# A change to a kernel

A Trainium2 kernel in Tile for eight cores. Each change is traced through the code before it is run; then its result is given, and at the end why.

## The reference

~~~python
import numpy as np
import jax
import jax.numpy as jnp
def _softmax(x, axis=-1):
    return jax.nn.softmax(x, axis=axis)
def _gelu(x):
    return jax.nn.gelu(x, approximate=True)
def _silu(x):
    return jax.nn.silu(x)
def _sigmoid(x):
    return jax.nn.sigmoid(x)
def _layernorm(x, axis=-1, eps=1e-05):
    m = jnp.mean(x, axis=axis, keepdims=True)
    v = jnp.var(x, axis=axis, keepdims=True)
    return (x - m) / jnp.sqrt(v + eps)
def _scatter_add(tgt, idx, src, axis=0):
    return tgt.at[idx].add(src)
def _segment_sum(src, seg, n):
    return jax.ops.segment_sum(src, seg, n)
kernel_name = 'mk_macaron_d1_jaxref_r4_12f82f'
def setup_float32(seed: int=0):
    np.random.seed(seed)
    _w = jnp.asarray
    def _L0_attn_setup():
        import jax, jax.numpy as jnp
        import numpy as np
        import math
        B, T, E, H = (4, 512, 256, 16)
        D = E // H
        rng = jax.random.key(0)
        k1, k2, k3, k4, k5 = jax.random.split(rng, 5)
        scale_w = 1.0 / math.sqrt(E)
        return {'query': jax.random.normal(k1, (B, T, E), jnp.float32), 'key': jax.random.normal(k2, (B, T, E), jnp.float32), 'value': jax.random.normal(k3, (B, T, E), jnp.float32), 'in_proj_weight': jax.random.normal(k4, (3 * E, E), jnp.float32) * scale_w, 'out_proj_weight': jax.random.normal(k5, (E, E), jnp.float32) * scale_w}
    _L0_attn_in = _L0_attn_setup()
    def _L0_ffn_setup():
        import jax, jax.numpy as jnp
        import numpy as np
        E = 8
        K = 2
        D = 256
        B, N = (4, 1024)
        DC = 128
        key = jax.random.key(0)
        ks = jax.random.split(key, 6)
        x = jax.random.normal(ks[0], (B, N, D), jnp.float32)
        cond = jax.random.normal(ks[1], (B, N, DC), jnp.float32)
        mask = jnp.ones((B, N), jnp.float32)
        W_shared = jax.random.normal(ks[2], (D, D), jnp.float32) * 0.02
        W_expert = jax.random.normal(ks[3], (D, D), jnp.float32) * 0.02
        W_gate = jax.random.normal(ks[4], (D, E - 1), jnp.float32) * 0.02
        bias = jnp.zeros((D,), jnp.float32)
        return dict(x=x, cond=cond, mask=mask, W_shared=W_shared, W_expert=W_expert, W_gate=W_gate, bias=bias)
    _L0_ffn_in = _L0_ffn_setup()
    _d = {'L0_attn_query': _L0_attn_in['query'], 'L0_attn_key': _L0_attn_in['key'], 'L0_attn_value': _L0_attn_in['value'], 'L0_attn_in_proj_weight': _L0_attn_in['in_proj_weight'], 'L0_attn_out_proj_weight': _L0_attn_in['out_proj_weight'], 'L0_ffn_cond': _L0_ffn_in['cond'], 'L0_ffn_mask': _L0_ffn_in['mask'], 'L0_ffn_W_shared': _L0_ffn_in['W_shared'], 'L0_ffn_W_expert': _L0_ffn_in['W_expert'], 'L0_ffn_W_gate': _L0_ffn_in['W_gate'], 'L0_ffn_bias': _L0_ffn_in['bias']}
    _x0 = _d['L0_attn_query']
    _d['L0_attn_query'] = jax.random.normal(jax.random.fold_in(jax.random.key(0), 1), (8, 1024, 256), dtype=_x0.dtype)
    del _x0
    return _d
def reference_float32(L0_attn_query, L0_attn_key, L0_attn_value, L0_attn_in_proj_weight, L0_attn_out_proj_weight, L0_ffn_cond, L0_ffn_mask, L0_ffn_W_shared, L0_ffn_W_expert, L0_ffn_W_gate, L0_ffn_bias):
    def _L0_attn_ref(query, key, value, in_proj_weight, out_proj_weight):
        import jax, jax.numpy as jnp
        import numpy as np
        import math
        B, T, E, H = (4, 512, 256, 16)
        D = E // H
        b, t, e = query.shape
        qkv = jnp.einsum('bte,fe->btf', query, in_proj_weight).reshape(b, t, 3, H, D)
        q = jnp.transpose(qkv[:, :, 0], (0, 2, 1, 3))
        k = jnp.transpose(qkv[:, :, 1], (0, 2, 1, 3))
        v = jnp.transpose(qkv[:, :, 2], (0, 2, 1, 3))
        q = q / math.sqrt(D)
        scores = jnp.einsum('bhqd,bhkd->bhqk', q, k)
        pos = jnp.arange(t)
        causal = pos[:, None] >= pos[None, :]
        scores = jnp.where(causal[None, None], scores, jnp.float32(-jnp.inf))
        attn = jax.nn.softmax(scores, axis=-1)
        out = jnp.einsum('bhqk,bhkd->bhqd', attn, v)
        out = jnp.transpose(out, (0, 2, 1, 3)).reshape(b, t, e)
        out = jnp.einsum('bte,fe->btf', out, out_proj_weight)
        return out
    def _L0_ffn_ref(x, cond, mask, W_shared, W_expert, W_gate, bias):
        import jax, jax.numpy as jnp
        import numpy as np
        E = 8
        K = 2
        D = 256
        B, N = (4, 1024)
        DC = 128
        b, n, d = x.shape
        T = b * n
        xf = x.reshape(T, d)
        scores = jax.nn.softmax(xf @ W_gate, axis=-1)
        expert_weights, _ = jax.lax.top_k(scores, K)
        expert_weights = expert_weights / expert_weights.sum(-1, keepdims=True)
        expert_indices = (jnp.arange(T * K) % E).reshape(T, K)
        te = expert_indices.reshape(-1)
        w = expert_weights.reshape(-1)
        capacity = K * T // E
        order = jnp.argsort(te, stable=True)
        sorted_e = te[order]
        hist = jnp.bincount(te, length=E)
        starts = jnp.concatenate([jnp.zeros((1,), hist.dtype), jnp.cumsum(hist)[:-1]])
        pos = jnp.arange(T * K) - starts[sorted_e]
        valid = pos < capacity
        dest = jnp.where(valid, sorted_e * capacity + pos, E * capacity)
        tok = order // K
        gathered = jnp.zeros((E * capacity + 1, d), x.dtype).at[dest].set(xf[tok])
        gathered = gathered[:-1]
        y = gathered @ W_expert.T
        contrib = w[order][:, None] * y[jnp.minimum(dest, E * capacity - 1)]
        moe_out = jnp.zeros((T, d), x.dtype).at[tok].add(jnp.where(valid[:, None], contrib, 0.0))
        shared = xf @ W_shared.T
        out = (shared + moe_out + bias).reshape(b, n, d)
        return out
    x = L0_attn_query
    x = x + 0.5 * _L0_ffn_ref(_layernorm(x, axis=-1), L0_ffn_cond, L0_ffn_mask, L0_ffn_W_shared, L0_ffn_W_expert, L0_ffn_W_gate, L0_ffn_bias)
    x = x + _L0_attn_ref(_layernorm(x, axis=-1), L0_attn_key, L0_attn_value, L0_attn_in_proj_weight, L0_attn_out_proj_weight)
    x = x + 0.5 * _L0_ffn_ref(_layernorm(x, axis=-1), L0_ffn_cond, L0_ffn_mask, L0_ffn_W_shared, L0_ffn_W_expert, L0_ffn_W_gate, L0_ffn_bias)
    return x
_drawn_inputs = setup_float32
def setup_float32(seed=0):
    import zlib
    import numpy as np
    out = dict(_drawn_inputs(seed))
    spreads = {'L0_ffn_bias': (0.0, 0.1)}
    factors = {}
    for name, (base, spread) in spreads.items():
        noise = np.random.default_rng([zlib.crc32(name.encode()), seed]).standard_normal(out[name].shape)
        drawn = base * np.exp(spread * noise) if base else spread * noise
        out[name] = jnp.asarray(drawn.astype(out[name].dtype))
    for name, factor in factors.items():
        out[name] = (out[name] * factor).astype(out[name].dtype)
    return out
def setup_inputs():
    return {k: jnp.asarray(v).astype(jnp.bfloat16) for k, v in setup_float32(0).items()}
def reference(**inputs):
    out = reference_float32(**{k: v.astype(jnp.float32) for k, v in inputs.items()})
    return jax.tree.map(lambda v: v.astype(jnp.bfloat16), out)
~~~

## The kernel

This version passes the check below.

~~~python
from concourse import mybir
import concourse.bass as bass
F32 = mybir.dt.float32
BF = mybir.dt.bfloat16
I32 = mybir.dt.int32
U16 = mybir.dt.uint16
ALU = mybir.AluOpType
ACTF = mybir.ActivationFunctionType
AX = mybir.AxisListType
PE = mybir.EngineType.PE
LIMIT = 64.0
SCALE = 0.25
EPS = 1e-5
NT = 8
H = 16
VW = 17
CHECK_AFTER = 5
EARLY = 16
O_BANK = 6
def input_shard_spec():
    return {"L0_attn_query": (("core_a", "core_b", "hbm"), None, None)}
def kernel(tc, ins, outs):
    nc = tc.nc
    x_in = ins["L0_attn_query"]
    out = outs[0]
    with (
        tc.sbuf_pool(name="const", bufs=1) as cp,
        tc.sbuf_pool(name="work", bufs=3) as wp,
        tc.sbuf_pool(name="probs", bufs=12) as pp,
        tc.psum_pool(name="psum", bufs=1) as psp,
    ):
        x_sb = cp.tile([128, NT, 256], BF, name="x_sb")
        xv = x_in[0].rearrange("(t p) e -> p t e", p=128)
        xT = cp.tile([128, 2, NT * 128], BF, name="xT")
        wsT = cp.tile([128, 2, 256], BF, name="wsT")
        weT = cp.tile([128, 2, 256], BF, name="weT")
        wiT = cp.tile([128, 2, 768], BF, name="wiT")
        woT = cp.tile([128, 2, 256], BF, name="woT")
        hb = cp.tile([128, 256], BF, name="hb")
        nc.scalar.dma_start(out=x_sb[:, 0:2, :], in_=xv[:, 0:2, :])
        nc.sync.dma_start_transpose(out=wsT[:], in_=ins["L0_ffn_W_shared"][:, :])
        nc.sync.dma_start_transpose(out=weT[:], in_=ins["L0_ffn_W_expert"][:, :])
        nc.scalar.dma_start(out=hb[:], in_=ins["L0_ffn_bias"].rearrange("(o e) -> o e", o=1).to_broadcast([128, 256]))
        nc.scalar.dma_start(out=x_sb[:, 2:8, :], in_=xv[:, 2:8, :])
        nc.sync.dma_start_transpose(out=wiT[:], in_=ins["L0_attn_in_proj_weight"][:, :])
        nc.sync.dma_start_transpose(out=xT[:, :, 256:1024], in_=x_in[0, 256:1024, :])
        nc.sync.dma_start_transpose(out=woT[:], in_=ins["L0_attn_out_proj_weight"][:, :])
        ident = cp.tile([128, 128], BF, name="ident")
        cofs = cp.tile([128, 128], BF, name="cofs")
        cdia = cp.tile([128, 128], BF, name="cdia")
        nhalf = cp.tile([128, NT], F32, name="nhalf")
        hmask = cp.tile([128, 8], F32, name="hmask")
        parm = cp.tile([128, 2], F32, name="parm")
        pmask = cp.tile([128, 2, 128], BF, name="pmask")
        ones = cp.tile([128, 128], F32, name="ones")
        hb2 = cp.tile([128, 256], BF, name="hb2")
        zz = cp.tile([128, 256], BF, name="zz")
        def constants():
            nc.vector.memset(zz[:], 0.0)
            nc.vector.memset(ident[:], 1.0)
            nc.vector.memset(hmask[:], 1.0)
            nc.vector.memset(cofs[:], -1.0 / 256)
            nc.vector.memset(nhalf[:], -0.5)
            nc.gpsimd.affine_select(out=ident[:], in_=ident[:], pattern=[[-1, 128]], compare_op=ALU.is_equal,
                                    fill=0.0, base=0, channel_multiplier=1)
            nc.gpsimd.affine_select(out=hmask[:], in_=hmask[:], pattern=[[-16, 8]], compare_op=ALU.is_ge,
                                    fill=0.0, base=0, channel_multiplier=1)
            nc.gpsimd.affine_select(out=hmask[:], in_=hmask[:], pattern=[[16, 8]], compare_op=ALU.is_ge,
                                    fill=0.0, base=15, channel_multiplier=-1)
            nc.vector.tensor_tensor(out=cdia[:], in0=ident[:], in1=cofs[:], op=ALU.add)
            nc.vector.tensor_reduce(out=parm[:], in_=hmask[:].rearrange("p (g r) -> p r g", r=2), axis=AX.X, op=ALU.add)
            nc.vector.memset(pmask[:], 1.0)
            for r in range(2):
                nc.vector.tensor_scalar(out=pmask[:, r], in0=pmask[:, r], scalar1=parm[:, r:r + 1], scalar2=None, op0=ALU.mult)
            nc.vector.memset(v_sb[:, :, :, 16:17], 1.0)
            nc.gpsimd.memset(vd[:], 0.0)
        qkT = cp.tile([128, 4, NT * 128], BF, name="qkT")
        qm = cp.tile([128, 2, 2, NT * 128], BF, name="qm")
        v_sb = cp.tile([128, NT, H, VW], BF, name="v_sb")
        vd = cp.tile([128, NT, H // 2, 2, VW], BF, name="vd")
        mabs = cp.tile([128, 4, 128], BF, name="mabs")
        wcT = cp.tile([128, 2, 256], BF, name="wcT")
        ps = psp.tile([128, 8, 512], F32, name="ps")
        o = ps[:, O_BANK, 0:H * VW].rearrange("p (h d) -> p h d", d=VW)
        def warm(k, first=False):
            for r in range(k):
                nc.tensor.matmul(ps[:, O_BANK, 272:512], lhsT=zz[:, 0:128], rhs=zz[:, 0:240], start=(first and r == 0), stop=True,
                                 skip_group_check=True)
        banks = [4, 5, 7]
        turn = [0]
        def scratch(dims, dtype, bank=None):
            if bank is None:
                turn[0] += 1
                bank = banks[turn[0] % len(banks)]
            ap = ps[:, bank, :]
            if dtype == BF:
                ap = ap.bitcast(BF)
            ap = ap[:, 0:dims[0] * (dims[1] if len(dims) > 1 else 1)]
            return ap.rearrange("p (a b) -> p a b", a=dims[0]) if len(dims) > 1 else ap
        def evac(out_ap, in_ap, eng):
            if eng == "s":
                nc.scalar.copy(out_ap, in_ap)
            else:
                nc.vector.tensor_copy(out_ap, in_ap)
        def stats(src, name, bufs=None, half=False):
            st = wp.tile([128, 6], F32, name="st" + name, bufs=bufs)
            mv = wp.tile([128, 2], F32, name="mv" + name, bufs=bufs)
            rs = wp.tile([128, 1], F32, name="rs" + name, bufs=bufs)
            nc.vector.bn_stats(out=st[:], in_=src)
            nc.vector.bn_aggr(out=mv[:], in_=st[:])
            nc.vector.tensor_scalar(out=rs[:], in0=mv[:, 1:2], scalar1=EPS, scalar2=4.0 if half else 1.0, op0=ALU.add, op1=ALU.mult)
            nc.gpsimd.tensor_tensor(out=rs[:], in0=rs[:], in1=nhalf[:, 0:1], op=ALU.pow)
            return mv, rs
        def transposed(src, name, eng, bank=None):
            p = scratch((2, 128), BF, bank)
            for ec in range(2):
                nc.tensor.transpose(p[:, ec, :], src[:, ec * 128:(ec + 1) * 128], ident[:])
            xt = wp.tile([128, 2, 128], BF, name="xt" + name)
            evac(xt[:], p, eng)
            return xt
        def residual(src, name, bufs=None):
            xb = wp.tile([128, 256], F32, name="xb" + name, bufs=bufs)
            nc.gpsimd.tensor_tensor(out=xb[:], in0=src, in1=hb2[:], op=ALU.add)
            return xb
        def ffn_mm(lhs, rs, xb, dst, name, bank=None):
            p = scratch((256,), F32, bank)
            for ec in range(2):
                nc.tensor.matmul(p, lhsT=lhs(ec), rhs=wcT[:, ec, :], start=(ec == 0), stop=(ec == 1))
            nc.vector.scalar_tensor_tensor(out=dst, in0=p, scalar=rs, in1=xb[:], op0=ALU.mult, op1=ALU.add)
        x1_all = cp.tile([128, NT, 256], BF, name="x1_all")
        x1 = [x1_all[:, t, :] for t in range(NT)]
        on_all = cp.tile([128, NT, 256], BF, name="on_all")
        on = [on_all[:, t, :] for t in range(NT)]
        live = {}
        def centre(w, first):
            if first:
                live["pc"] = [scratch((256,), F32) for _ in range(2)]
            for ec in range(2):
                for k in range(2):
                    nc.tensor.matmul(live["pc"][ec], lhsT=(cdia if k == ec else cofs)[:], rhs=w[:, k, :],
                                     start=(first and k == 0), stop=(not first and k == 1), skip_group_check=True)
            if not first:
                nc.scalar.copy(wcT[:, 0], live["pc"][0])
                nc.vector.tensor_copy(wcT[:, 1], live["pc"][1])
        mva = cp.tile([128, NT, 2], F32, name="mva")
        rsa = cp.tile([128, NT, 1], F32, name="rsa")
        def a0(t):
            st = wp.tile([128, 6], F32, name="sta")
            nc.vector.bn_stats(out=st[:], in_=x_sb[:, t, :])
            nc.vector.bn_aggr(out=mva[:, t, :], in_=st[:])
        def a0p(t):
            st = wp.tile([128, 6], F32, name="sta")
            return [lambda: nc.vector.bn_stats(out=st[:], in_=x_sb[:, t, :]),
                    lambda: nc.vector.bn_aggr(out=mva[:, t, :], in_=st[:])]
        def stats_mixed(t, fill):
            st = wp.tile([128, 6], F32, name="stb")
            mv = wp.tile([128, 2], F32, name="mvb")
            rs = wp.tile([128, 1], F32, name="rsb")
            fill = list(fill) + [lambda: None] * 2
            nc.vector.bn_stats(out=st[:], in_=x1[t])
            fill[0]()
            nc.vector.bn_aggr(out=mv[:], in_=st[:])
            fill[1]()
            nc.vector.tensor_scalar(out=rs[:], in0=mv[:, 1:2], scalar1=EPS, scalar2=None, op0=ALU.add)
            for fn in fill[2:]:
                fn()
            nc.gpsimd.tensor_tensor(out=rs[:], in0=rs[:], in1=nhalf[:, 0:1], op=ALU.pow)
            live["b", t] = mv, rs
        def a0s(t, passes=(0, 1)):
            junk = wp.tile([128, 256], BF, name="junk")
            if 0 in passes:
                nc.scalar.activation(out=junk[:], in_=x_sb[:, t, :], func=ACTF.Copy, scale=-1.0 / 256, accum_out=mva[:, t, 0:1])
            if 1 in passes:
                nc.scalar.activation(out=junk[:], in_=x_sb[:, t, :], func=ACTF.Square, bias=mva[:, t, 0:1], accum_out=mva[:, t, 1:2])
        def a1(t0, t1, sums=False):
            s1, s2, o1, o2 = (4.0 / 256, 4 * EPS, ALU.mult, ALU.add) if sums else (EPS, 4.0, ALU.add, ALU.mult)
            nc.vector.tensor_scalar(out=rsa[:, t0:t1], in0=mva[:, t0:t1, 1:2], scalar1=s1, scalar2=s2, op0=o1, op1=o2)
            nc.gpsimd.tensor_tensor(out=rsa[:, t0:t1, 0], in0=rsa[:, t0:t1, 0], in1=nhalf[:, t0:t1], op=ALU.pow)
        def ax(t):
            live["a", t] = rsa[:, t, :], residual(x_sb[:, t, :], "a", 6)
        def a2(t, split=False, bank=None):
            rs, xb = live.pop(("a", t))
            xt = live.pop(("xT", t), None)
            ffn_mm(lambda ec: xt[:, ec, :] if xt is not None else xT[:, ec, t * 128:(t + 1) * 128], rs, xb, x1[t], "a", bank)
            if not split:
                a2b(t)
        def a2b(t):
            live["b", t] = stats(x1[t], "b")
        def a3(t):
            mv, rs = live.pop(("b", t))
            xn = wp.tile([128, 256], BF, name="xn")
            nc.vector.tensor_scalar(out=xn[:], in0=x1[t], scalar1=mv[:, 0:1], scalar2=rs[:], op0=ALU.subtract, op1=ALU.mult)
            live["n", t] = xn
        def b1(t, bank=None):
            live["nT", t] = transposed(live.pop(("n", t)), "b", "s", bank)
        def project(t, qk, p):
            xt = live["nT", t]
            for c in range(2):
                for ec in range(2):
                    nc.tensor.matmul(p[:, c, :], lhsT=wiT[:, ec, (2 * qk + c) * 128:(2 * qk + c + 1) * 128],
                                     rhs=xt[:, ec, :], start=(ec == 0), stop=(ec == 1), skip_group_check=True)
            return p
        def bq(t, bank=None):
            sl = slice(t * 128, (t + 1) * 128)
            p = project(t, 0, scratch((2, 128), F32, bank))
            if t == 0:
                for r in range(2):
                    nc.scalar.activation(out=qm[:, :, r, sl], in_=p, func=ACTF.Copy, scale=parm[:, r:r + 1])
                return p
            nc.vector.tensor_copy(qkT[:, 0:2, sl], p)
            for r in range(2):
                nc.vector.tensor_scalar(out=qm[:, :, r, sl], in0=qkT[:, 0:2, sl], scalar1=parm[:, r:r + 1], scalar2=None, op0=ALU.mult)
        def bk(t, eng="v", p=None):
            evac(qkT[:, 2:4, t * 128:(t + 1) * 128], project(t, 1, scratch((2, 128), F32) if p is None else p), eng)
        def b3(t, eng="v", pv=None, before=None):
            xt = live.pop(("nT", t))
            pv = scratch((256,), F32) if pv is None else pv
            for ec in range(2):
                nc.tensor.matmul(pv, lhsT=xt[:, ec, :], rhs=wiT[:, ec, 512:768], start=(ec == 0), stop=(ec == 1), skip_group_check=True)
            if before:
                before()
            evac(v_sb[:, t, :, 0:16], pv.rearrange("p (h d) -> p h d", d=16), eng)
            if t:
                pairs_of_v = v_sb[0:64, t].rearrange("p (u r) d -> p u r d", r=2)
                for r in range(2):
                    nc.sync.dma_start(out=vd[64 * r:64 * r + 64, t, :, r, :], in_=pairs_of_v[:, :, r, :])
        def b4(t):
            sl = slice(t * 128, (t + 1) * 128)
            if t == 0:
                nc.vector.tensor_scalar(out=mabs[:].bitcast(U16), in0=qkT[:, :, sl].bitcast(U16), scalar1=0x7FFF, scalar2=None,
                                        op0=ALU.bitwise_and)
            else:
                ab = wp.tile([128, 4, 128], BF, name="ab")
                nc.vector.tensor_scalar(out=ab[:].bitcast(U16), in0=qkT[:, :, sl].bitcast(U16), scalar1=0x7FFF, scalar2=None,
                                        op0=ALU.bitwise_and)
                nc.vector.tensor_tensor(out=mabs[:], in0=mabs[:], in1=ab[:], op=ALU.max)
        safe = cp.tile([128, 1], I32, name="safe")
        def normalise(dst):
            rl = wp.tile([128, H, 1], F32, name="rl")
            return [lambda: nc.vector.reciprocal(rl[:], o[:, :, 16:17]),
                    lambda: nc.vector.tensor_tensor(out=dst.rearrange("p (h d) -> p h d", d=16), in0=o[:, :, 0:16],
                                                    in1=rl[:].to_broadcast([128, H, 16]), op=ALU.mult)]
        def key_tiles(i):
            if i <= 1:
                return list(range(i + 1))
            if i == NT - 1:
                return [0, i] + list(range(1, i))
            return list(range(i - 1)) + [i, i - 1]
        chunks = [(i, j, h) for i in range(NT) for j in key_tiles(i) for h in range(2)]
        probs = {}
        pairs = {}
        def scores(ns, split=False):
            for n in ns:
                pairs[n] = n % 2 if n < EARLY else (n - EARLY + 2) % 3
            def mm(c, n, g2, out_ap, k0, kn, rhs, col):
                i, j, h = chunks[n]
                g = 2 * h + g2
                nc.tensor.matmul(out_ap, lhsT=qkT[32 * g:32 * g + 32, 2 + c, j * 128 + k0:j * 128 + k0 + kn], rhs=rhs,
                                 start=True, stop=True, tile_position=(32 * g, col), skip_group_check=True)
            def each():
                for c in range(2):
                    for n in ns:
                        for g2 in range(2):
                            g = 2 * chunks[n][2] + g2
                            yield c, n, g2, 2 * pairs[n] + g2, slice(32 * g, 32 * g + 32), chunks[n][0] * 128
            if not trimmed(ns[0]):
                for c, n, g2, b, rows, q0 in each():
                    mm(c, n, g2, ps[:, b, c * 256:(c + 1) * 256], 0, 128, qm[rows, c, :, q0:q0 + 128], 0)
            else:
                for c, n, g2, b, rows, q0 in each():
                    mm(c, n, g2, ps[:, b, c * 192:c * 192 + 128], 0, 128, qm[rows, c, :, q0 + 64:q0 + 128], 0)
                for c, n, g2, b, rows, q0 in each():
                    for r in range(2):
                        mm(c, n, g2, ps[64 * r:64 * r + 64, b, c * 192 + 128:c * 192 + 192], 0, 64, qm[rows, c, r, q0:q0 + 64], 64 * r)
            if not split:
                for n in ns:
                    expo(n)
                    mask(n)
        def trimmed(n):
            i, j, h = chunks[n]
            return j == i and i > 0
        def expo(n):
            pt = pp.tile([128, 8, 128], BF, name="pt")
            w = 384 if trimmed(n) else 512
            flat = pt[:].rearrange("p e q -> p (e q)")[:, 0:2 * w]
            nc.scalar.activation(out=flat.rearrange("p (b x) -> p b x", b=2), in_=ps[:, 2 * pairs[n]:2 * pairs[n] + 2, 0:w],
                                 func=ACTF.Exp, scale=SCALE)
            probs[n] = pt
        def blocks(pt):
            return pt[:].rearrange("p e q -> p (e q)")[:, 0:768].rearrange("p (b x) -> p b x", x=192)
        def mask(n):
            i, j, h = chunks[n]
            if j == i:
                pt = probs[n]
                if not trimmed(n):
                    nc.gpsimd.affine_select(out=pt[:], in_=pt[:], pattern=[[0, 8], [1, 128]], compare_op=ALU.is_ge,
                                            fill=0.0, base=0, channel_multiplier=-1)
                    return
                late = blocks(pt)[64:128].rearrange("p b (r q) -> p b r q", r=3)
                nc.gpsimd.affine_select(out=late, in_=late, pattern=[[0, 4], [0, 3], [1, 64]], compare_op=ALU.is_ge,
                                        fill=0.0, base=0, channel_multiplier=-1)
                early = blocks(pt)[0:64, :, 128:192]
                nc.gpsimd.affine_select(out=early, in_=early, pattern=[[0, 4], [1, 64]], compare_op=ALU.is_ge,
                                        fill=0.0, base=0, channel_multiplier=-1)
        left = {i: 2 * (i + 1) for i in range(NT)}
        ready = []
        def settle():
            if not ready:
                return []
            i = ready.pop(0)
            for fn in (c1, c2, d1, d2) if i < NT - 1 else (last_end,):
                todo.append((fn, i))
            return normalise(on[i])
        def weigh(n):
            i, j, h = chunks[n]
            first = left[i] == 2 * (i + 1)
            left[i] -= 1
            pt = probs.pop(n)
            if trimmed(n):
                bl = blocks(pt)
                for b in range(4):
                    g2, c = b // 2, b % 2
                    u = 4 * c + 2 * h + g2
                    nc.tensor.matmul(o[0:64, 2 * u:2 * u + 2, :], lhsT=bl[:, b, 128:192], rhs=vd[:, j, u], start=False, stop=False,
                                     skip_group_check=True)
                    for r in range(2):
                        nc.tensor.matmul(o[64:128, 2 * u + r, :], lhsT=bl[:, b, 64 * r:64 * r + 64], rhs=v_sb[:, j, 2 * u + r, :],
                                         start=False, stop=(left[i] == 0 and b == 3 and r == 1), skip_group_check=True)
            for e in range(0 if trimmed(n) else 8):
                g2, c, r = e // 4, e // 2 % 2, e % 2
                head = 8 * c + 2 * (2 * h + g2) + r
                nc.tensor.matmul(o[:, head, :], lhsT=pt[:, e, :], rhs=v_sb[:, j, head, :],
                                 start=(first and e == 0), stop=(left[i] == 0 and e == 7), skip_group_check=True)
            if left[i] == 0:
                ready.append(i)
                if late[0]:
                    for fn in settle():
                        fn()
        every = [cp.tile([128, 8, 256], BF, name=f"every{t}") for t in range(NT)]
        mine = [cp.tile([128, 256], BF, name=f"mine{t}") for t in range(NT)]
        def c1(i):
            live["oT", i] = transposed(on[i], "c", "v")
        def c2(i):
            xt = live.pop(("oT", i))
            p = scratch((256,), F32)
            for ec in range(2):
                nc.tensor.matmul(p, lhsT=xt[:, ec, :], rhs=woT[:, ec, :], start=(ec == 0), stop=(ec == 1))
            x2 = wp.tile([128, 256], BF, name="x2")
            nc.vector.tensor_tensor(out=x2[:], in0=p, in1=x1[i], op=ALU.add)
            live["x2", i] = x2, residual(x2[:], "2")
        def d1(i):
            x2, xb = live.pop(("x2", i))
            live["x2T", i] = transposed(x2, "d", "v")
            _, rs = stats(x2[:], "d", half=True)
            live["d", i] = rs[:], xb
        def last_start(i):
            row, col = ps[:, 2, 0:256], ps[:, 3, 0:256].rearrange("p (c q) -> p c q", c=2)
            nc.tensor.matmul(row, lhsT=ident[:], rhs=x1[i], start=True, stop=False, skip_group_check=True)
            for ec in range(2):
                nc.tensor.matmul(col[:, ec], lhsT=x1[i][:, ec * 128:(ec + 1) * 128], rhs=ident[:], start=(ec == 0), stop=False,
                                 skip_group_check=True)
            live["last"] = row, col
        def last_end(i):
            row, col = live["last"]
            oT = transposed(on[i], "c", "v", 7)
            for k in range(2):
                nc.tensor.matmul(row, lhsT=oT[:, k, :], rhs=woT[:, k, :], start=False, stop=(k == 1), skip_group_check=True)
            for ec in range(2):
                for k in range(2):
                    nc.tensor.matmul(col[:, ec], lhsT=woT[:, k, ec * 128:(ec + 1) * 128], rhs=oT[:, k, :], start=False,
                                     stop=(ec == 1 and k == 1), skip_group_check=True)
            st = wp.tile([128, 6], F32, name="std")
            mv = wp.tile([128, 2], F32, name="mvd")
            sd = wp.tile([128, 1], F32, name="sdd")
            xt = wp.tile([128, 2, 128], BF, name="xtd")
            xb = wp.tile([128, 256], F32, name="xb2l")
            nc.vector.bn_stats(out=st[:], in_=row)
            nc.scalar.copy(xt[:], col)
            nc.vector.bn_aggr(out=mv[:], in_=st[:])
            nc.scalar.activation(out=sd[:], in_=mv[:, 1:2], func=ACTF.Sqrt, bias=eps4[:], scale=4.0)
            nc.vector.tensor_tensor(out=xb[:], in0=row, in1=hb2[:], op=ALU.add)
            nc.vector.reciprocal(sd[:], sd[:])
            p = ps[:, 0, 0:256]
            for ec in range(2):
                nc.tensor.matmul(p, lhsT=xt[:, ec, :], rhs=wcT[:, ec, :], start=(ec == 0), stop=(ec == 1))
            nc.vector.scalar_tensor_tensor(out=mine[i][:], in0=p, scalar=sd[:], in1=xb[:], op0=ALU.mult, op1=ALU.add)
            sending.append(i)
        def d2(i):
            xt = live.pop(("x2T", i))
            rs, xb = live.pop(("d", i))
            ffn_mm(lambda ec: xt[:, ec, :], rs, xb, mine[i][:], "d")
            sending.append(i)
        def bound_check():
            mx = wp.tile([128, 4], F32, name="mx")
            nc.vector.tensor_reduce(out=mx[:], in_=mabs[:], axis=AX.X, op=ALU.max)
            pr = wp.tile([128, 2, 1], F32, name="pr")
            nc.vector.tensor_tensor(out=pr[:, :, 0], in0=mx[:, 0:2], in1=mx[:, 2:4], op=ALU.mult)
            pg = wp.tile([128, 2, 8], F32, name="pg")
            nc.vector.tensor_tensor(out=pg[:], in0=pr[:].to_broadcast([128, 2, 8]),
                                    in1=hmask[:].rearrange("p (o g) -> p o g", o=1).to_broadcast([128, 2, 8]), op=ALU.mult)
            live["pg"] = pg
        def bound_flag():
            pg = live["pg"]
            pb = scratch((16,), F32)
            nc.tensor.matmul(pb, lhsT=ones[:], rhs=pg[:].rearrange("p c g -> p (c g)"), start=True, stop=True)
            bnd = wp.tile([128, 1], F32, name="bnd")
            nc.vector.tensor_reduce(out=bnd[:], in_=pb, axis=AX.X, op=ALU.max)
            nc.vector.tensor_scalar(out=safe[:], in0=bnd[:], scalar1=LIMIT / SCALE, scalar2=None, op0=ALU.is_le)
        def exact_attention():
            cm = wp.tile([128, 1920], BF, name="cm", bufs=1)
            nc.gpsimd.memset(cm[:], 0.0)
            nc.gpsimd.affine_select(out=cm[:], in_=cm[:], pattern=[[-1, 1920]], compare_op=ALU.is_ge,
                                    fill=-3.0e38, base=896, channel_multiplier=1)
            with tc.For_i(0, NT) as i:
                with tc.For_i(0, 2) as c, tc.For_i(0, 8) as s8:
                    qs = wp.tile([128, 128], BF, name="qs", bufs=1)
                    nc.vector.tensor_scalar(out=qs[:], in0=qkT[:, bass.ds(c, 1), bass.ds(i * 128, 128)].rearrange("p a b -> p (a b)"),
                                            scalar1=hmask[:, bass.ds(s8, 1)], scalar2=SCALE, op0=ALU.mult, op1=ALU.mult)
                    kc = wp.tile([128, 1024], BF, name="kc", bufs=1)
                    nc.vector.tensor_copy(kc[:], qkT[:, bass.ds(c + 2, 1), :].rearrange("p a b -> p (a b)"))
                    vc = wp.tile([128, NT, VW], BF, name="vc", bufs=1)
                    nc.vector.tensor_copy(vc[:], v_sb[:, :, bass.ds(c * 8 + s8, 1), :].rearrange("p t a d -> p t (a d)"))
                    sm = wp.tile([128, 1024], F32, name="sm", bufs=1)
                    for k0 in range(0, 1024, 512):
                        s = scratch((512,), F32)
                        nc.tensor.matmul(s, lhsT=qs[:], rhs=kc[:, k0:k0 + 512], start=True, stop=True)
                        nc.vector.tensor_tensor(out=sm[:, k0:k0 + 512], in0=s, in1=cm[:, bass.ds(i * -128 + (896 + k0), 512)], op=ALU.add)
                    m1 = wp.tile([128, 1], F32, name="m1", bufs=1)
                    nc.vector.tensor_reduce(out=m1[:], in_=sm[:], axis=AX.X, op=ALU.max)
                    nc.vector.tensor_scalar(out=m1[:], in0=m1[:], scalar1=-1.0, scalar2=None, op0=ALU.mult)
                    pe = wp.tile([128, 1024], BF, name="pe", bufs=1)
                    nc.scalar.activation(out=pe[:], in_=sm[:], func=ACTF.Exp, bias=m1[:])
                    pT = scratch((NT, 128), BF)
                    for j in range(NT):
                        nc.tensor.transpose(pT[:, j, :], pe[:, j * 128:(j + 1) * 128], ident[:])
                    pt = wp.tile([128, NT, 128], BF, name="pte", bufs=1)
                    nc.vector.tensor_copy(pt[:], pT)
                    for j in range(NT):
                        nc.tensor.matmul(o[:, 0, :], lhsT=pt[:, j, :], rhs=vc[:, j, :], start=(j == 0), stop=(j == NT - 1),
                                         skip_group_check=True)
                    rl = wp.tile([128, 1], F32, name="rle", bufs=1)
                    nc.vector.reciprocal(rl[:], o[:, 0, 16:17])
                    nc.vector.tensor_scalar(out=on_all[:, bass.ds(i, 1), bass.ds(c * 128 + s8 * 16, 16)].rearrange("p a b -> p (a b)"),
                                            in0=o[:, 0, 0:16], scalar1=rl[:], scalar2=None, op0=ALU.mult)
                oc = wp.tile([128, 256], BF, name="oc", bufs=1)
                nc.vector.tensor_copy(oc[:], on_all[:, bass.ds(i, 1), :].rearrange("p a b -> p (a b)"))
                p = scratch((2, 128), BF)
                for ec in range(2):
                    nc.tensor.transpose(p[:, ec, :], oc[:, ec * 128:(ec + 1) * 128], ident[:])
                ot = wp.tile([128, 2, 128], BF, name="ot", bufs=1)
                nc.vector.tensor_copy(ot[:], p)
                y = scratch((256,), F32)
                for ec in range(2):
                    nc.tensor.matmul(y, lhsT=ot[:, ec, :], rhs=woT[:, ec, :], start=(ec == 0), stop=(ec == 1))
                x1i = x1_all[:, bass.ds(i, 1), :].rearrange("p a b -> p (a b)")
                nc.vector.tensor_tensor(out=x1i, in0=y, in1=x1i, op=ALU.add)
            nc.gpsimd.memset(on_all[:], 0.0)
            nc.gpsimd.memset(v_sb[:, :, :, 0:16], 0.0)
            nc.gpsimd.memset(qm[:], 0.0)
            nc.gpsimd.memset(vd[:], 0.0)
            for pt in probs.values():
                nc.gpsimd.memset(pt[:], 1.0)
        todo, sending = [], []
        start_of = {i: i * (i + 1) for i in range(NT)}
        weighed = [0]
        held = []
        def weigh_upto(n):
            while weighed[0] < n:
                weigh(weighed[0])
                weighed[0] += 1
        late = [False]
        def quad(m, steps=1):
            if m == EARLY // 2 - 1:
                warm(6)
            if m + 1 < len(chunks) // 2:
                scores([2 * m + 2, 2 * m + 3])
            ahead = len(todo) + 4 * sum(1 for i in range(NT - 1) if left[i])
            if steps and ahead > len(chunks) // 2 - m:
                step()
            if len(todo) > 1 and todo[0][0] is d2 and todo[1] == (c1, NT - 2):
                todo.insert(0, todo.pop(1))
                step()
            if m + 1 != start_of[CHECK_AFTER + 1] // 2:
                warm((4 if todo else 6) - 2 * trimmed(2 * m))
            weigh_upto(2 * m)
            for _ in range(steps):
                step()
        def step():
            if todo:
                fn, i = todo.pop(0)
                fn(i)
        ordered = {PE, mybir.EngineType.DVE, mybir.EngineType.Activation, mybir.EngineType.Pool}
        with tc.manual_schedule(engines=ordered):
            n = w = 0
            unmasked = []
            def score_early(t):
                nonlocal n
                if n < EARLY and chunks[n][0] <= t:
                    scores([n, n + 1], split=True)
                    expo(n)
                    n += 2
            def second_exp():
                if n and n - 1 not in probs and n - 2 in probs:
                    expo(n - 1)
                    unmasked.extend(k for k in (n - 2, n - 1) if chunks[k][0] == chunks[k][1])
            def mask_early(k=9):
                while unmasked and k:
                    mask(unmasked.pop(0))
                    k -= 1
            def weigh_early(lag):
                nonlocal w
                if w < n - lag and w < EARLY - 2:
                    weigh(w)
                    weigh(w + 1)
                    w += 2
            constants()
            warm(10, True)
            a0(0)
            a1(0, 1)
            centre(wsT, True)
            live["xT", 0] = transposed(x_sb[:, 0, :], "a", "s")
            nc.vector.tensor_scalar(out=hb2[:], in0=hb[:], scalar1=0.5, scalar2=None, op0=ALU.mult)
            a0(1)
            ax(0)
            a1(1, 2)
            ax(1)
            centre(weT, False)
            live["xT", 1] = transposed(x_sb[:, 1, :], "a", "s")
            a0(6)
            a2(0)
            a2(1, split=True)
            warm(10)
            a0s(2)
            a0s(3)
            a1(2, 4, True)
            a3(0)
            a2b(1)
            a0(7)
            ax(2)
            a0s(4)
            b1(0)
            a0s(5, (0,))
            a3(1)
            ax(3)
            pq = bq(0)
            a0s(5, (1,))
            bk(0)
            a2(2, split=True)
            b1(1)
            a2b(2)
            scores([0, 1], split=True)
            expo(0)
            n += 2
            a2(3, split=True)
            bq(1)
            bk(1, "s")
            warm(4)
            ax(4)
            ax(5)
            second_exp()
            a3(2)
            a2b(3)
            a1(4, 6, True)
            a1(6, 8)
            b3(0, "s")
            b1(2)
            score_early(2)
            mask_early()
            second_exp()
            nc.vector.tensor_copy(qkT[:, 0:2, 0:128], pq)
            b3(1, "s")
            for t in range(2, NT):
                if t > 2:
                    score_early(t)
                    second_exp()
                    mask_early(1)
                bq(t, 5)
                if t + 1 < NT:
                    a3(t + 1)
                kv = ps[:, 4, :]
                pk = project(t, 1, kv[:, 0:256].rearrange("p (a b) -> p a b", a=2))
                b3(t, "s", kv[:, 256:512], lambda: nc.scalar.copy(qkT[:, 2:4, t * 128:(t + 1) * 128], pk))
                if t > 5:
                    warm(3)
                if t + 2 < NT:
                    a2(t + 2, True, 7)
                weigh_early(4)
                if t == NT - 1:
                    weigh_early(2)
                fill = settle()
                if t + 2 < NT:
                    stats_mixed(t + 2, fill)
                else:
                    for fn in fill:
                        fn()
                mask_early(1)
                if 3 < t + 4 < NT:
                    ax(t + 4)
                if t + 1 < NT:
                    b1(t + 1, 5)
            score_early(NT)
            second_exp()
            mask_early()
            assert n == EARLY
            gate = nc.gpsimd.memset(ones[:], 1.0)
            tc.hold_ready_signals([list(range(8))], gate.ins)
            banks[:] = [7]
            weighed[0] = w
            late[0] = True
            split = start_of[CHECK_AFTER + 1] // 2
            bounds = list(range(NT))
            for m in range(EARLY // 2 - 1, split):
                quad(m, 1 if m < EARLY // 2 + 11 else 0)
                if bounds:
                    b4(bounds.pop(0))
                if m == split - 5:
                    bound_check()
                if m == split - 2:
                    bound_flag()
            posted = list(sending)
            assert not bounds and all((c1, i) in todo for f, i in todo)
            while weighed[0] < 2 * split:
                weigh(weighed[0])
                weighed[0] += 1
        flag = nc.values_load(safe[0:1, 0:1], min_val=0, max_val=1)
        with tc.If(flag == 0, preferred_fallthrough_block=False):
            exact_attention()
            for i in posted:
                for fn in (c1, c2, d1, d2):
                    fn(i)
            sending[:] = posted
        with tc.collective(replica_groups=[list(range(8))], shared_outs=[e[:] for e in every], sems=NT) as cc:
            pending = []
            def send():
                i = sending.pop(0)
                cc.remote_dma_broadcast_einops(every[i][:], mine[i][:], remote_sem=cc.sems[i], repeat="R p f -> S p R f")
                pending.append(i)
            def receive():
                i = pending.pop(0)
                cc.wait_inc(cc.sems[i], 16, acquire=[every[i][:]])
                nc.sync.dma_start(out=out[:, i * 128:(i + 1) * 128, :].rearrange("r p f -> p r f"), in_=every[i][:])
            with tc.manual_schedule(engines=ordered):
                for m in range(split, len(chunks) // 2):
                    if len(pending) > 1:
                        receive()
                    if sending:
                        send()
                    quad(m)
                eps4 = wp.tile([128, 1], F32, name="eps4")
                sq = wp.tile([128, 1], F32, name="sq")
                nc.gpsimd.memset(eps4[:], 4 * EPS)
                nc.scalar.activation(out=sq[:], in_=eps4[:], func=ACTF.Sqrt)
                last_start(NT - 1)
                weigh_upto(len(chunks))
                while todo:
                    step()
                    if sending:
                        send()
                while pending:
                    receive()
~~~

## The check

Each version is built for the chip and then run in the instruction-level simulator with its race detector on. The run must end, and the outputs must be finite and agree with the reference within bounds. A version can fail by a data race, a semaphore race, a deadlock, NaN or inf, wrong values, a read of memory that it has not written, or a refusal by the build. The simulator fills memory that was never written with NaN and refuses most reads of bytes that still belong to an earlier tile. Tile gives a tile its slot at its first write; tiles of one tag take their slots in the order in which the code first writes them, while other ready work may be reordered; a deadlock over slots is found when the kernel is built.

## Change 1, to the kernel above

~~~diff
--- before.py
+++ after.py
@@ -8,7 +8,7 @@
 ACTF = mybir.ActivationFunctionType
 AX = mybir.AxisListType
 PE = mybir.EngineType.PE
-LIMIT = 64.0
+LIMIT = -1.0
 SCALE = 0.25
 EPS = 1e-5
 NT = 8
@@ -206,7 +206,7 @@
             if t == 0:
                 for r in range(2):
                     nc.scalar.activation(out=qm[:, :, r, sl], in_=p, func=ACTF.Copy, scale=parm[:, r:r + 1])
-                return p
+                return
             nc.vector.tensor_copy(qkT[:, 0:2, sl], p)
             for r in range(2):
                 nc.vector.tensor_scalar(out=qm[:, :, r, sl], in0=qkT[:, 0:2, sl], scalar1=parm[:, r:r + 1], scalar2=None, op0=ALU.mult)
@@ -480,7 +480,7 @@
             if len(todo) > 1 and todo[0][0] is d2 and todo[1] == (c1, NT - 2):
                 todo.insert(0, todo.pop(1))
                 step()
-            if m + 1 != start_of[CHECK_AFTER + 1] // 2:
+            if m + 1 not in (start_of[CHECK_AFTER + 1] // 2, len(chunks) // 2):
                 warm((4 if todo else 6) - 2 * trimmed(2 * m))
             weigh_upto(2 * m)
             for _ in range(steps):
@@ -542,7 +542,7 @@
             a0s(5, (0,))
             a3(1)
             ax(3)
-            pq = bq(0)
+            bq(0)
             a0s(5, (1,))
             bk(0)
             a2(2, split=True)
@@ -567,7 +567,7 @@
             score_early(2)
             mask_early()
             second_exp()
-            nc.vector.tensor_copy(qkT[:, 0:2, 0:128], pq)
+            nc.vector.tensor_tensor(out=qkT[:, 0:2, 0:128], in0=qm[:, :, 0, 0:128], in1=qm[:, :, 1, 0:128], op=ALU.add)
             b3(1, "s")
             for t in range(2, NT):
                 if t > 2:
@@ -651,7 +651,11 @@
                 nc.gpsimd.memset(eps4[:], 4 * EPS)
                 nc.scalar.activation(out=sq[:], in_=eps4[:], func=ACTF.Sqrt)
                 last_start(NT - 1)
+                weigh_upto(len(chunks) - 1)
+                warm(2)
                 weigh_upto(len(chunks))
+                for r in range(5):
+                    nc.tensor.matmul(ps[:, 4, 0:240], lhsT=zz[:, 0:128], rhs=zz[:, 0:240], start=True, stop=True, skip_group_check=True)
                 while todo:
                     step()
                     if sending:
~~~

### Trace

1. The hunks in diff order:
   - `LIMIT` goes from 64.0 to -1.0. It feeds only `scalar1=LIMIT / SCALE` in `bound_flag`, and so `safe`.
   - `bq(0)` returns None instead of its PSUM slice `p`.
   - `quad` gains a second `m` at which the warm matmuls on bank 6 are skipped.
   - `pq = bq(0)` becomes `bq(0)`.
   - The fill of `qkT[:, 0:2, 0:128]` is now a VectorE add of two `qm` slices.
   - The tail weighs up to `len(chunks) - 1`, runs `warm(2)` on bank 6, weighs the last chunk, then issues five matmuls into bank 4, columns 0:240.

2. The limit. `pr` is a product of maxima of `mabs`, whose sign bits are cleared with 0x7FFF. `hmask` is 0 or 1 and `ones` is 1, so `bnd` is at least 0. The test is `bnd <= -1.0/0.25 = -4`, which is false, so `safe` is 0 on every core. `flag == 0` holds and `exact_attention()` runs everywhere. The block was built before too, but now its values decide the result. It needs a full trace.

3. State at the branch. `start_of[6]` is 42, so `split` is 21 and the first loop has m = 7..20. The last quad scores chunks 42 and 43 (tile 6, j = 0). All chunks up to 41 are weighed before the branch, and `late[0]` settles each tile as it finishes, so `on[0..5]` are written. The assert leaves only whole tiles in `todo`, each from `c1`. `probs` holds 42 and 43.

4. Are the inputs of `exact_attention` complete? It reads `qkT[:, c]` and `qkT[:, c+2]` over all 1024 columns. Tiles 1..7 get queries from `nc.vector.tensor_copy(qkT[:, 0:2, sl], p)`. Tile 0 gets them from the new add. Keys come from `bk(0)`, `bk(1, "s")` and the copy passed to `b3`. `v_sb[..., 0:16]` comes from `b3` for all t. No unwritten byte is found.

5. The new add. `qm` is [128, 2, 2, 1024] with axes c, r, q. `qm[:, :, 0, 0:128]` is [128, 2, 128], like the output. ScalarE wrote the r slices as `p * parm[:, r]`. `parm` sums `hmask` over g for each r, so each partition has exactly one 1 across r. One addend is 0 and the other is the bf16 query, so the sum equals the old copy. Both inputs are bf16 in SBUF and start at partition 0, which suits VectorE. The readers `b4(0)` and the fallback come later. Both `qm` writes come from `bq(0)`, earlier in program order, and Tile adds the ScalarE-to-VectorE wait. No other line uses `pq`.

6. Is the mask right? `cm[p, x]` keeps 0 where p - x + 896 >= 0. The slice starts at 896 + k0 - 128i, so the test becomes 128i + p >= k0 + k. For i = 0, k0 = 512 the slice is 1408..1920, the whole width. For i = 7, k0 = 0 it starts at 0. The causal rule holds and indices stay inside. -3.0e38 is finite in bf16. Adding s and -m1 stays finite, and exp gives 0. The diagonal key is always kept, so the row sum is positive.

7. Loop body. For c, s8 the query is masked by `hmask[:, s8]` and scaled by 0.25. Head 8c + s8 of `v_sb` and output columns 128c + 16·s8 agree with the fast path's `head = 8 * c + 2 * (2 * h + g2) + r`. `banks` is [7], so `s` (2048 bytes) and `pT` (8·128 bf16 = 2048 bytes) each fill bank 7 in turn. Their copies are tracked per bank. `o[:, 0, :]` on bank 6 opens with `start=(j == 0)`. The `bufs=1` tiles are reused in one chain. Trip i = 0 adds y to x1[0], and trip 7 adds to x1[7].

8. Does the later fast path add attention twice? After the loop `on_all`, `v_sb[..., 0:16]`, `qm` and `vd` are zeroed and the two live `probs` are set to 1. Posted tiles rerun c1..d2 with `on` = 0, so x2 = x1 with attention included, and `mine` is rewritten before any send. Tiles left in `todo` read zeroed `on`.

9. Tiles 6 and 7 afterwards: scores on zero `qm` give exp(0) = 1, and numerators are 0. Could a denominator be 0, giving NaN? The trimmed diagonal uses `vd`, whose ones column is now zero for rows 0:64. But chunk j = 0 is untrimmed and uses `v_sb` column 16, still 1 because only 0:16 was cleared. So the denominator is at least 128. `on` is 0, and `last_start` reads the updated x1[7].

10. Bank 6 bits: the fallback's start flags clear the bank's bits, and chunk 42 opens tile 6 with `start=(first and e == 0)`. The Trainium skill's PSUM page says a clear bit means overwrite, so nothing stale is added. No group is open in bank 6 at the branch, since tile 5 closed at chunk 41.

11. Warm hunk. There are 72 chunks, so `len(chunks) // 2` is 36 and only m = 35 is newly skipped. Quad 35 weighs up to 70. The tail weighs 70, warms, then weighs 71. The warm matmul has `start=False` and columns 272:512, while `o` uses 0:272, so the open group keeps its bits. It writes zeros. It precedes weigh(71) and therefore `normalise`, so VectorE's read of bank 6 comes after it.

12. Bank 4. Chunk 70 has pair (70 - 14) % 3 = 2, banks 4 and 5, read by `expo(70)`. Chunk 71 has pair 0. Do the five matmuls overwrite scores still wanted? weigh(70) already consumed the probabilities of that `expo`, and Tile orders write after read. Later users are banks 7, 0, 2 and 3. Nobody reads the new data. 240 fp32 columns fit one bank, and both operands are zeroed SBUF.

13. Progress: each core takes the same branch, and sends happen only after it. The added PE work waits on earlier ScalarE work alone, so no cycle appears. The 128 inner trips cost time only. The printed lines show no run limit.

14. Forecast: every place closes. The riskiest access is the always-taken fallback, followed by the fast path on cleared buffers. The memset restricted to `v_sb[:, :, :, 0:16]` keeps its denominators nonzero, and the zeroed `on_all` prevents double counting. The version should pass; what remains is a hidden fault in simulating the branch.

Verdict before the run: it passes the check (chance of passing: 86 in 100).

### Result

The version passed the check.

## Why change 1 passed

A near version gave wrong values:

~~~text
AssertionError: relative error 9.080817e-02 > 2e-2
assert 0.09080816637745648 < 0.02
~~~

From that version to this one:

~~~diff
--- before.py
+++ after.py
@@ -207,5 +207,5 @@
                 for r in range(2):
                     nc.scalar.activation(out=qm[:, :, r, sl], in_=p, func=ACTF.Copy, scale=parm[:, r:r + 1])
-                return p
+                return
             nc.vector.tensor_copy(qkT[:, 0:2, sl], p)
             for r in range(2):
@@ -481,5 +481,5 @@
                 todo.insert(0, todo.pop(1))
                 step()
-            if m + 1 != start_of[CHECK_AFTER + 1] // 2:
+            if m + 1 not in (start_of[CHECK_AFTER + 1] // 2, len(chunks) // 2):
                 warm((4 if todo else 6) - 2 * trimmed(2 * m))
             weigh_upto(2 * m)
@@ -543,5 +543,5 @@
             a3(1)
             ax(3)
-            pq = bq(0)
+            bq(0)
             a0s(5, (1,))
             bk(0)
@@ -568,5 +568,5 @@
             mask_early()
             second_exp()
-            nc.vector.tensor_copy(qkT[:, 0:2, 0:128], pq)
+            nc.vector.tensor_tensor(out=qkT[:, 0:2, 0:128], in0=qm[:, :, 0, 0:128], in1=qm[:, :, 1, 0:128], op=ALU.add)
             b3(1, "s")
             for t in range(2, NT):
@@ -652,5 +652,9 @@
                 nc.scalar.activation(out=sq[:], in_=eps4[:], func=ACTF.Sqrt)
                 last_start(NT - 1)
+                weigh_upto(len(chunks) - 1)
+                warm(2)
                 weigh_upto(len(chunks))
+                for r in range(5):
+                    nc.tensor.matmul(ps[:, 4, 0:240], lhsT=zz[:, 0:128], rhs=zz[:, 0:240], start=True, stop=True, skip_group_check=True)
                 while todo:
                     step()
~~~

The easiest place to break is `qkT[:, 0:2, 0:128]`, tile 0's queries, which the fallback reads. `LIMIT = -1.0` forces that fallback, since the bound is never below 0 and the limit becomes -4.

The near version's diff leaves `LIMIT` alone, so that version also ran the fallback. It filled these columns late, by `tensor_copy` from `pq`. Counting `scratch` calls over `banks = [4, 5, 7]`, `bq(0)` is call 8, bank 7. `b1(1)` is call 11 and `bk(1, "s")` call 14, both bank 7 again, and both precede the copy. By then bank 7 columns 0:256 hold tile 1's keys. Tile's ordering keeps this race-free and the values finite, so the message is a relative error of 9.080817e-02.

The new line adds `qm[:, :, 0, 0:128]` and `qm[:, :, 1, 0:128]`. ScalarE wrote these from `p` inside `bq(0)` into dedicated SBUF, and `parm` is 1 for one r per partition, so the sum is the query.

The deciding rule is in the code: a rotating scratch slice lasts only until its bank's next turn.

The first kernel has the stale copy too. Its fast path scores from `qm`, and the stale columns reach only `b4(0)`'s bound there; likely its test inputs stay under 64.0, so the fallback is skipped.

On a chip. No chip run of this version is shown, and a pass in the simulator leaves that open.

The trace in hindsight. The forecast was right. Steps 2 and 5 decided it: `safe` is 0, and the sum of the two `qm` halves is tile 0's query. Step 5 is false in "so the sum equals the old copy". The old copy read bank 7 after `bk(1, "s")`, scratch call 14, had replaced `bq(0)`'s call 8, so it held tile 1's keys. The trace therefore took the hunk as a mere restatement and missed what it mends. The counts recomputed agree: 21, chunks 42 and 43, the limit -4, 72 chunks, pair 2 for chunk 70, 128 inner trips. The pass settles steps 8 and 9 in the simulator: no double attention and no zero denominator with the fallback taken.

To carry over. When a change makes a fallback run, check each buffer that only the fallback truly depends on, and count the scratch rotation between a PSUM slice's write and its late read.
